# A change to a kernel

A Trainium2 kernel in raw Bass. Each change is traced through the code before it is run; then its result is given, and at the end why.

## The inputs

The reference program's inputs, by name, type and shape:

~~~text
x: float32 [50000, 128]
src: int32 [25000]
dst: int32 [25000]
edge_attr_64: float32 [25000, 64]
edge_weight: float32 [25000]
L0_gnn_W1: float32 [128, 128]
L0_gnn_b1: float32 [128]
L0_gnn_W2: float32 [128, 128]
L0_gnn_b2: float32 [128]
L1_gnn_Wqk: float32 [128, 128]
L1_gnn_bqk: float32 [128]
L1_gnn_Wv: float32 [128, 128]
L1_gnn_bv: float32 [128]
L1_gnn_Wo: float32 [128, 128]
L1_gnn_bo: float32 [128]
L1_gnn_gamma: float32 [128]
L1_gnn_beta: float32 [128]
L2_gnn_We1: float32 [320, 32]
L2_gnn_be1: float32 [32]
L2_gnn_We2: float32 [32, 128]
L2_gnn_be2: float32 [128]
L2_gnn_Wn1: float32 [256, 64]
L2_gnn_bn1: float32 [64]
L2_gnn_Wn2: float32 [64, 128]
L2_gnn_bn2: float32 [128]
L3_gnn_W: float32 [128, 128]
L3_gnn_b: float32 [128]
L3_gnn_gamma: float32 [128]
L3_gnn_beta: float32 [128]
~~~

## The kernel

This version passes the check below. Parts that the changes do not touch are left out, as marked.

~~~python
import math
from contextlib import ExitStack, contextmanager
import concourse.bass as bass
from concourse import mybir
F32 = mybir.dt.float32
BF16 = mybir.dt.bfloat16
F16 = mybir.dt.float16
I32 = mybir.dt.int32
ALU = mybir.AluOpType
ACT = mybir.ActivationFunctionType
AX_X = mybir.AxisListType.X
P = 128
D = 128
# ... lines 14 to 17 left out
NT = 200
EP = NT * P
# ... lines 20 to 23 left out
NH = 52
NTP = NH * G
# ... lines 26 to 30 left out
TW = 132
# ... lines 32 to 47 left out
def pipeline(eng, n, parts, slots=2):
# ... lines 49 to 51 left out
    def step(k):
        for part, lag, more in parts:
            if 0 <= k - lag < n + more:
                part(k - lag, (k - lag) % slots)
    for k in range(deep):
        step(k)
    with eng.Fori(0, looped - slots + 1, slots) as i:
        for k in range(deep, deep + slots):
            for part, lag, _ in parts:
                part(i + (k - lag), (k - lag) % slots)
    for k in range(deep + looped, max(n + lag + more for _, lag, more in parts)):
        step(k)
def unrolled(n, parts, slots):
    parts = [(p + (0,))[:3] for p in parts]
    for k in range(max(n + lag + more for _, lag, more in parts)):
        for part, lag, more in parts:
            if 0 <= k - lag < n + more:
                part(k - lag, (k - lag) % slots)
def bounded(eng, count, *parts):
    with eng.Fori(0, count - 1, 2) as i:
        for part in parts:
            part(i, 0)
            part(i + 1, 1)
def bounded_from(eng, first, count, *parts):
    with eng.Fori(first, count - 1, 2) as i:
        for part in parts:
            part(i, 0)
            part(i + 1, 1)
# ... lines 80 to 99 left out
def build(nc, t, debug):
    root = ExitStack()
    with root:
# ... lines 103 to 111 left out
        first_d = dram("first_d", (EP,))
        x2_d = dram("x2_d", (NN + EP, D))
        x3_d = dram("x3_d", (NN + EP, D))
        v_d = dram("v_d", (NN, TW))
# ... lines 116 to 154 left out
        urow = sb("urow", [1, 2 * TW])
        R = {n: sb("r_" + n, [P, D]) for n in ("b1", "b2", "bo", "bvo", "gamma", "beta", "bgamma", "bbeta", "b3")}
        C = {n: sb("c_" + n, [P, 1]) for n in ("be1", "be2", "bn1", "bqk", "bv")}
# ... lines 158 to 160 left out
        bank = [root.enter_context(nc.psum_tensor(f"bank{i}", [P, 512], F32)) for i in range(8)]
# ... lines 162 to 169 left out
        def load_carry(eng, g, s):
            return eng.dma_start(carry[P - 1:P, s % 4, :, :].rearrange("a j e -> a (j e)"),
                                 first_d[bass.ds(g * (G * P), G * P)].rearrange("(a e) -> a e", a=1))
# ... lines 173 to 175 left out
        def summing_parts(dve, st, tmp, root, rs, nb, link, mixed, rooted, inverted, scaled):
# ... lines 177 to 190 left out
            def weighting(columns, factor, weighted, late):
                def part(g, s):
                    at = (s + late) % rs.shape[1]
                    dve.wait_ge(inverted, g + late + 1)
                    nc.vector.tensor_tensor(rs[:, at, columns], rs[:, at, columns], factor(g, s), ALU.mult).then_inc(weighted, 1)
                return part
# ... lines 197 to 201 left out
        def rooting(act, tmp, root, mixed, rooted):
            def part(k, s):
# ... lines 204 to 206 left out
            return part
# ... lines 208 to 214 left out
        with phase() as c:
# ... lines 216 to 219 left out
            rowsF = sb("rowsF", [NT // 2, 4, 2, P], F32, c)
            wq, wv, wo, wqT, wvT = (sb(f"ld_{n}", [P, D], F32, c) for n in ("q", "v", "o", "qT", "vT"))
            tmpF, nextF = (sb(n, [P, NT], F32, c) for n in ("tmpF", "nextF"))
            tmpI = sb("tmpI", [P, NT], I32, c)
            split = {n: sb("sp_" + n, [P, NTP], F32, c) for n in ("hs", "ls", "hl", "hd", "ld")}
            cnt = sb("cnt", [P, 1], F32, c)
            before = sb("before", [NT // 2, 2], I32, c)
            beforeF = sb("beforeF", [NT // 2, 2], F32, c)
            firsts = sb("firsts", [NT // 2, 2, P], F32, c)
# ... lines 229 to 237 left out
            last_low = sb("last_low", [P, NT], F32, c)
            bc, bcd, bcs = (sb(n, [P, 2, G * P], F32, c) for n in ("bc", "bcd", "bcs"))
            ix = sb("ix", [P, 2, G], I32, c)
            er, h = (sb(n, [P, 2, G, D], F32, c) for n in ("er", "h"))
            mask, combine = (sb(n, [P, 2, G, G * P], F32, c) for n in ("mask", "combine"))
            st = sb("st", [P, 2, G, 6], F32, c)
            tmp = sb("tmp", [P, 2, 3, G], F32, c)
            neg, root, rs, nb = (sb(n, [P, 2, G], F32, c) for n in ("neg", "root", "rs", "nb"))
            in_group = sb("in_group", [P, 2, G], F32, c)
            counts = sb("counts", [P, NT], F32, c)
            sumT, sumTL = (sb(n, [P, 2, G * P], F32, c) for n in ("sumT", "sumTL"))
            edgesT = sb("edgesT", [P, 2, 64], F32, c)
            edge_cols = sb("edge_cols", [P, 2, P], F32, c)
            across = sb("across", [P, D + 2], F32, c)
            reach = sb("reach", [P, 2, G * P], F32, c)
            he = sb("he", [P, 2, G, D], F32, c)
            binv = sb("binv", [P, 2, G], F32, c)
            add = sb("add", [P, 2, G, D], F32, c)
            junk = sb("junk", [P, G * P], F32, c)
            later = sb("later", [P, 3, G], F32, c)
            to = sb("to", [P, 2, G], I32, c)
            to_all = sb("to_all", [P, NT], I32, c)
            dump = sb("dump", [P, G], F32, c)
            ms = sb("ms", [P, 2, G, 8], F32, c)
            dinv = sb("dinv", [P, NT], F32, c)
            last_cols = sb("last_cols", [P, 2 * G], F32, c)
            weight = [W["W1"], W["W2"]]
            loads, zeroed, zero_ready, vec, columns_ps, columns_in, weights_ps, act_link, rows_out, x_copied, \
                hot_ready, lows_ready, hot_used, deg_ready, root_ready, totals_ready, offsets_ps, meta_ready, meta_out, \
                groups_ready, cols_ready, cols_ps, set_up, firsts_ready = (sem(n) for n in (
                    "loads", "zeroed", "zero_ready", "vec", "columns_ps", "columns_in", "weights_ps", "act_link", "rows_out",
                    "x_copied", "hot_ready", "lows_ready", "hot_used", "deg_ready", "root_ready", "totals_ready", "offsets_ps",
                    "meta_ready", "meta_out", "groups_ready", "cols_ready", "cols_ps", "set_up", "firsts_ready"))
            ms_in = [sem(f"ms_in{s}") for s in range(2)]
            q = [{n: sem(f"c{conv}_{n}") for n in (
                "ix_ready", "stats_link", "mixed", "rooted", "inverted", "scaled", "row_link", "h_ready", "mask_ready",
                "sums_ps", "sums_in", "across_ps", "across_in", "reach_ready", "he_ps", "count_link", "binv_ready", "he_ready",
                "combine_ready", "comb_ps", "later_link", "to_ready", "add_ready", "added", "landed", "last_cols_ready",
                "last_ps", "last_in")} for conv in range(2)]
            er_in, bc_in, sums_out, sums_back, bcd_in, bcs_in = (
# ... lines 278 to 283 stand in the diff
                    enumerate(("src", "dst", "next_dst"))]
            plan += [(before[:, 1:2], as_col(t["dst"][(NT // 2) * P - 1:EP - 1:P])),
                     (before[1:NT // 2, 0:1], as_col(t["dst"][P - 1:(NT // 2) * P - 1:P])),
                     (before[0:1, 0:1], as_col(t["next_dst"][EP - 1:EP]))]
            plan += [(K[:, :], t["consts"][:, 0:K_COLS]), (K0[:, :], t["consts"][:, K_COLS:K_COLS + Z_COLS])]
            plan += [(rowsF[:, 3, :, :], t["edge_weight"].rearrange("(a r p) -> r a p", a=2, p=P))]
            plan += [(wq[:, :], t["L1_gnn_Wqk"]), (wv[:, :], t["L1_gnn_Wv"]), (wo[:, :], t["L1_gnn_Wo"]),
                     (W["W1"][:, :], t["L0_gnn_W1"]), (W["W2"][:, :], t["L0_gnn_W2"]), (W["W3"][:, :], t["L3_gnn_W"]),
                     (W["We1a"][:, 0:32], t["L2_gnn_We1"][0:D, :]), (W["We1b"][:, 0:32], t["L2_gnn_We1"][D:2 * D, :]),
                     (W["We1c"][0:64, 0:32], t["L2_gnn_We1"][2 * D:2 * D + 64, :]), (W["We2"][0:32, :], t["L2_gnn_We2"]),
                     (W["Wn1a"][:, 0:64], t["L2_gnn_Wn1"][0:D, :]), (W["Wn1b"][:, 0:64], t["L2_gnn_Wn1"][D:2 * D, :]),
                     (W["Wn2"][0:64, :], t["L2_gnn_Wn2"]),
                     (W["Wn2"][64:65, :], t["L2_gnn_bn2"].rearrange("(a n) -> a n", a=1)),
                     (C["be1"][0:32, :], as_col(t["L2_gnn_be1"])), (C["be2"][:, :], as_col(t["L2_gnn_be2"])),
                     (C["bn1"][0:64, :], as_col(t["L2_gnn_bn1"])), (C["bqk"][:, :], as_col(t["L1_gnn_bqk"])),
                     (C["bv"][:, :], as_col(t["L1_gnn_bv"])),
                     (wb[0:1, :], t["L3_gnn_b"].rearrange("(a n) -> a n", a=1)),
                     (wb[1:2, :], t["consts"][0:1, K_ROW1:K_ROW1 + P])]
            plan += [(R[dst][:, :], t[n].partition_broadcast(P)) for dst, n in
                     (("b1", "L0_gnn_b1"), ("b2", "L0_gnn_b2"), ("bo", "L1_gnn_bo"), ("gamma", "L1_gnn_gamma"),
                      ("beta", "L1_gnn_beta"), ("bgamma", "L3_gnn_gamma"), ("bbeta", "L3_gnn_beta"), ("b3", "L3_gnn_b"))]
            with nc.Block() as block:
                @block.sync
                def _(sp):
                    for dst, src in plan:
                        sp.dma_start(dst, src, allow_slow_non_contiguous=True).then_inc(loads, 16)
# ... lines 310 to 323 stand in the diff
                            sp.wait_ge(e["mask_ready"], g + 1)
                            sp.dma_start(bc[:, s, :], dst_d[bass.ds(g * (G * P), G * P)].partition_broadcast(P)).then_inc(
                                bc_in[conv][s], 16)
                        def store_sums(g, s):
                            sp.wait_ge(e["sums_in"], g + 3)
# ... lines 329 to 334 stand in the diff
                                sp.dma_start(sum1_d[k * P * 28:(k + 1) * P * 28, :].rearrange("(p r) f -> p (r f)", p=P),
                                              zero_rows[:, 0:28 * D]).then_inc(zeroed, 16)
                            sp.dma_start(sum1_d[NN:NN + G * P, :].rearrange("(p r) f -> p (r f)", p=P), zero_rows[:, 0:G * D]).then_inc(
                                zeroed, 16)
                            sp.wait_ge(meta_ready, 1)
                            sp.dma_start(meta_d.rearrange("(p l) m -> p (l m)", p=NHI),
                                         meta[:, :, :].rearrange("p l m -> p (l m)")).then_inc(meta_out, 16)
                        for s in range(2):
                            hold("sp", sp, sums_out[conv][s], n * 8 + 16)
                        def load_back(g, s):
                            sp.wait_ge(e["he_ps"], g + 1)
                            sp.dma_start(sumTL[:, s, :], sum_d[bass.ds(g * P, P), :]).then_inc(sums_back[conv][s], 16)
                            sp.wait_ge(e["reach_ready"], g + 1)
                            sp.dma_start(bcd[:, s, :], dst_d[bass.ds(g * (G * P), G * P)].partition_broadcast(P)).then_inc(
                                bcd_in[conv][s], 16)
                            sp.wait_ge(e["combine_ready"], g + 1)
                            sp.dma_start(bcs[:, s, :], src_d[bass.ds(g * (G * P), G * P)].partition_broadcast(P)).then_inc(
                                bcs_in[conv][s], 16)
                        bounded(sp, n, load_back)
                    stages(0)
                    stages(1)
# ... lines 356 to 361 stand in the diff
                    nc.gpsimd.memset(eps[:, :], EPS).then_inc(zero_ready, 1)
                    nc.gpsimd.memset(combine[:, :, :, :], 0.0).then_inc(zero_ready, 1)
                    nc.gpsimd.memset(high_rows[:, :, :], 1.0).then_inc(zero_ready, 1)
                    nc.gpsimd.memset(carry[:, :, :, :], 0.0).then_inc(zero_ready, 1)
                    pool.wait_ge(groups_ready, 1)
                    n = groups_of_low(pool)
                    def stages(conv):
                        e = q[conv]
                        def gathers(g, s):
                            pool.wait_ge(e["h_ready"], g + 1)
                            nc.gpsimd.tensor_copy(ix[:, s, :], srcI[:, bass.ds(g * G, G)]).then_inc(e["ix_ready"], 1)
                            hold("pool", pool, e["ix_ready"], g + 1)
                            for j in range(G):
                                gather(pool, er[:, s, j, :], t["x"] if conv == 0 else sum1_d, ix[:, s, j:j + 1], er_in[conv][s])
                                if conv == 1:
                                    gather(pool, ms[:, s, j, :], meta_d, ix[:, s, j:j + 1], ms_in[s])
                        if conv == 1:
                            pool.wait_ge(meta_out, 16)
                        bounded(pool, n, gathers)
                        if conv == 0:
                            pool.wait_ge(zeroed, 16 * (NN // (P * 28) + 1))
                        else:
                            pool.wait_ge(x_copied, 16 * (NX // COPY))
                        def scatter(g, s):
                            if conv == 1:
                                nc.gpsimd.tensor_copy(to[:, s, :], to_all[:, bass.ds(g * G, G)]).then_inc(e["to_ready"], 1)
                            hold("pool", pool, e["to_ready"], g + 1)
                            hold("pool", pool, e["add_ready"], g + 3)
                            for j in range(G):
                                pool.indirect_dma_start(out=sum1_d if conv == 0 else x1_d,
                                                        out_offset=bass.IndirectOffsetOnAxis(ap=to[:, s, j:j + 1], axis=0),
                                                        in_=add[:, s, j, :], in_offset=None,
                                                        compute_op=ALU.add).then_inc(e["added"], 16)
                            pool.wait_ge(e["added"], g * (16 * G) + 16 * G)
                            pool.sem_inc(e["landed"], 1)
                        pool.sem_inc(e["landed"], 2)
                        bounded(pool, n, scatter)
                    stages(0)
                    stages(1)
                @block.tensor
                def _(pe):
                    pe.wait_ge(loads, 16 * len(plan))
                    nc.tensor.transpose(bank[4][:, 0:D], wq[:, :], ident)
                    nc.tensor.transpose(bank[4][:, D:2 * D], wv[:, :], ident).then_inc(weights_ps, 1)
# ... lines 406 to 412 stand in the diff
                    nc.tensor.matmul(bank[5][:, 0:D], wqT[:, :], wqT[:, :], start=True, stop=True)
                    nc.tensor.matmul(bank[5][:, D:D + 1], wqT[:, :], C["bqk"][:, :], start=True, stop=True)
                    nc.tensor.matmul(bank[6][0:1, 0:D], C["bqk"][:, :], wqT[:, :], start=True, stop=True)
                    nc.tensor.matmul(bank[6][0:1, D:D + 1], C["bqk"][:, :], C["bqk"][:, :], start=True, stop=True)
                    nc.tensor.matmul(bank[7][:, 0:D], wvT[:, :], wo[:, :], start=True, stop=True)
                    nc.tensor.matmul(bank[7][:, D:2 * D], C["bv"][:, :].to_broadcast([P, P]), wo[:, :], start=True,
                                     stop=True).then_inc(weights_ps, 1)
                    pe.wait_ge(cols_ready, 1)
                    nc.tensor.matmul(bank[4][:, 0:1], ones, cnt[:, :], start=True, stop=True)
                    nc.tensor.matmul(bank[4][:, 1:2], edge_cols[:, 0, :], ones[:, 0:1], start=True, stop=True).then_inc(cols_ps, 1)
                    pe.wait_ge(groups_ready, 1)
                    n = groups_of_low(pe)
                    pe.sem_inc(hot_used, 2)
                    pe.wait_ge(set_up, 1)
                    def histogram(g, s, of_low=False):
                        pe.wait_ge(hot_ready, g + 1)
                        pe.wait_ge(lows_ready, g + 1)
                        for j in range(G):
                            nc.tensor.matmul(bank[0][0:NHI, :], hot[:, s, j, 0:NHI], lows[:, s, 0, j, :], start=False, stop=False,
                                             skip_group_check=True)
                            if of_low:
                                nc.tensor.matmul(bank[1][0:NHI, :], hot[:, s, j, 2 * NHI:], lows[:, s, 0, j, :], start=False,
                                                 stop=False, skip_group_check=True)
                            last = nc.tensor.matmul(bank[2][0:NHI, :], hot[:, s, j, NHI:2 * NHI], lows[:, s, 1, j, :], start=False,
                                                    stop=False, skip_group_check=True)
                        last.then_inc(hot_used, 1)
                    def stages(conv):
                        e = q[conv]
                        pe.sem_inc(e["sums_ps"], 2)
                        pe.sem_inc(e["he_ps"], 2)
                        pe.sem_inc(e["comb_ps"], 2)
                        def sums(g, s):
                            if conv == 0:
                                histogram(g, s, True)
                            pe.wait_ge(e["h_ready"], g + 3)
                            pe.wait_ge(e["mask_ready"], g + 3)
                            pe.wait_ge(e["sums_in"], g + 1)
                            for k in range(G):
                                last = nc.tensor.matmul(group_sums[s][:, :], h[:, s, k, :], mask[:, s, k, :], start=k == 0,
                                                        stop=k == G - 1)
                            last.then_inc(e["sums_ps"], 1)
                        bounded(pe, n, sums)
                        if conv == 0:
                            bounded_from(pe, n, NH, histogram)
                            pe.wait_ge(totals_ready, 1)
                            nc.tensor.matmul(bank[5][0:NHI, 0:1], K0[0:NHI, Z_AFTER:Z_AFTER + NHI], totals[:, :], start=True,
                                             stop=True).then_inc(offsets_ps, 1)
                        pe.wait_ge(e["sums_in"], n + 2)
                        if conv == 0:
                            pe.wait_ge(cols_ready, 2)
                            nc.tensor.matmul(side[:, D:D + 1], edge_cols[:, 1, :], ones[:, 0:1], start=True, stop=True)
                        nc.tensor.matmul(side[:, 0:D], edgesT[:, :, :].rearrange("p b r -> p (b r)"), weight[conv][:, :], start=True,
                                         stop=True).then_inc(e["across_ps"], 1)
                        pe.wait_ge(e["across_in"], 1)
                        def hyperedges(g, s):
                            pe.wait_ge(e["reach_ready"], g + 3)
                            hold("pe", pe, sums_back[conv][s], pre_count(g, s, 1))
                            pe.wait_ge(e["he_ready"], g + 1)
                            for j in range(G):
                                at, tile = (j % 2) * TW, slice(j * P, (j + 1) * P)
                                nc.tensor.matmul(he_bank[j // 2][:, at:at + D + 1], reach[:, s, tile], across[:, 0:D + 1], start=True,
                                                 stop=False)
                                last = nc.tensor.matmul(he_bank[j // 2][:, at:at + D], sumTL[:, s, tile], weight[conv][:, :],
                                                        start=False, stop=True)
                            last.then_inc(e["he_ps"], 1)
                        def combined(g, s):
                            pe.wait_ge(e["he_ready"], g + 2)
                            pe.wait_ge(e["combine_ready"], g + 3)
                            pe.wait_ge(e["add_ready"], g + 1)
                            for j in range(G):
                                for k in range(j + 1):
                                    last = nc.tensor.matmul(comb_bank[s][:, j * P:(j + 1) * P], combine[:, s, k, j * P:(j + 1) * P],
                                                            he[:, s, k, :], start=k == 0, stop=k == j)
                            last.then_inc(e["comb_ps"], 1)
                        lagged(pe, n, hyperedges, combined)
                        pe.wait_ge(e["last_cols_ready"], 1)
                        for s in range(2):
                            for k in range(G):
                                last = nc.tensor.matmul(side[:, 256:256 + D],
                                                        last_cols[:, s * G + k:s * G + k + 1].to_broadcast([P, P]), he[:, s, k, :],
                                                        start=s + k == 0, stop=s + k == G)
                        last.then_inc(e["last_ps"], 1)
                    stages(0)
                    stages(1)
                @block.scalar
                def _(act):
                    act.preload_act_table(ACT.Sqrt)
                    act.wait_ge(weights_ps, 1)
                    nc.scalar.activation(wqT[:, :], bank[4][:, 0:D], ACT.Copy)
                    nc.scalar.activation(wvT[:, :], bank[4][:, D:2 * D], ACT.Copy).then_inc(act_link, 1)
                    act.wait_ge(weights_ps, 2)
                    nc.scalar.activation(Wscore[:, :], bank[5][:, 0:D + 1], ACT.Copy)
                    for j in range(2):
                        nc.scalar.activation(urow[:, j * TW:j * TW + D + 1], bank[6][0:1, 0:D + 1], ACT.Copy)
                    nc.scalar.activation(W["Wvo"][:, :], bank[7][:, 0:D], ACT.Copy).then_inc(act_link, 1)
                    act.wait_ge(zero_ready, 2)
                    act.wait_ge(groups_ready, 1)
                    n = groups_of_low(act)
                    act.wait_ge(set_up, 1)
                    def signs(g, s):
                        hold("act", act, hot_used, g + 1)
                        for j in range(G):
                            last = nc.scalar.activation(lows[:, s, 0, j, :], iota[:, :], ACT.Sign,
                                                        bias=split["ls"][:, bass.ds(g * G + j, 1)])
                        last.then_inc(lows_ready, 1)
                    def stages(conv):
                        e = q[conv]
                        act.sem_inc(e["h_ready"], 2)
                        act.sem_inc(e["sums_in"], 2)
                        act.sem_inc(e["he_ready"], 1)
                        act.sem_inc(e["add_ready"], 2)
                        def relus(g, s):
                            if conv == 0:
                                signs(g, s)
                                act.wait_ge(e["mixed"], g + 1)
                                nc.scalar.activation(root[:, s, :], tmp[:, s, 2, :], ACT.Sqrt, bias=eps[:, :],
                                                     scale=1.0 / D).then_inc(e["rooted"], 1)
                            act.wait_ge(e["scaled"], g + 1)
                            act.wait_ge(e["sums_ps"], g + 1)
                            if conv == 0:
                                for j in range(G):
                                    last = nc.scalar.activation(h[:, s, j, :], er[:, s, j, :], ACT.Relu, bias=nb[:, s, j:j + 1],
                                                                scale=rs[:, s, j:j + 1])
                            else:
                                last = nc.scalar.activation(h[:, s, :, :], er[:, s, :, :], ACT.Relu)
                            last.then_inc(e["h_ready"], 1)
                        def sums(g, s):
                            act.wait_ge(e["sums_ps"], g + 3)
                            hold("act", act, sums_out[conv][s], (g - s) * 8 + 16)
                            nc.scalar.activation(edgesT[:, 0, bass.ds(g, 1)], group_sums[s][:, 0:1], ACT.Copy)
                            nc.scalar.activation(edgesT[:, 1, bass.ds(g, 1)], group_sums[s][:, G * P - 1:G * P], ACT.Copy)
                            nc.scalar.activation(sumT[:, s, :], group_sums[s][:, :], ACT.Copy).then_inc(e["sums_in"], 1)
                        lagged(act, n, relus, sums)
                        if conv == 0:
                            for k in range(NX // COPY):
                                act.dma_start(x1_d[k * COPY:(k + 1) * COPY, :].rearrange("(p r) f -> p (r f)", p=P),
                                              t["x"][k * COPY:(k + 1) * COPY, :].rearrange("(p r) f -> p (r f)", p=P)).then_inc(x_copied, 16)
                            bounded_from(act, n, NH, signs)
                            act.wait_ge(deg_ready, 1)
                            nc.scalar.activation(a["root"][:, :], a["w"][:, :], ACT.Sqrt).then_inc(root_ready, 1)
                        def rows_of_edges(g, s):
                            act.wait_ge(e["binv_ready"], g + 1)
                            act.wait_ge(e["comb_ps"], g + 1)
                            for j in range(G):
                                last = nc.scalar.activation(he[:, s, j, :], he_bank[j // 2][:, (j % 2) * TW:(j % 2) * TW + D], ACT.Copy,
                                                            scale=binv[:, s, j:j + 1])
                            last.then_inc(e["he_ready"], 1)
                        def additions(g, s):
                            act.wait_ge(e["comb_ps"], g + 3)
                            hold("act", act, e["landed"], g + 1)
                            if conv == 0:
                                last = nc.scalar.activation(add[:, s, :, :], comb_bank[s][:, :].rearrange("p (j f) -> p j f", j=G),
                                                            ACT.Copy)
                            else:
                                for j in range(G):
                                    last = nc.scalar.activation(add[:, s, j, :], comb_bank[s][:, j * P:(j + 1) * P], ACT.Copy,
                                                                scale=dinv[:, bass.ds(g * G + j, 1)])
                            last.then_inc(e["add_ready"], 1)
                        lagged(act, n, rows_of_edges, additions)
                    stages(0)
                    stages(1)
                @block.vector
                def _(dve):
                    count = [0]
                    def link(ins):
# ... lines 578 to 591 stand in the diff
                    link(nc.vector.tensor_copy(srcI[:, :], srcF[:, :]))
                    link(nc.vector.tensor_copy(dstI[:, :], dstF[:, 1:NT + 1]))
                    dve.wait_ge(cols_ps, 1)
                    link(nc.vector.tensor_copy(across[:, D + 1:D + 2], bank[4][:, 1:2]))
                    link(nc.vector.tensor_scalar(cnt[:, :], bank[4][:, 0:1], float(LOW_STEP + 1), float(LOW_STEP - 1), ALU.max, ALU.add))
                    link(nc.vector.tensor_copy(low_groups[:, :], cnt[:, :]))
                    link(nc.vector.tensor_single_scalar(low_groups[:, :], low_groups[:, :], 10, ALU.arith_shift_right))
                    link(nc.vector.tensor_copy(cnt[:, :], low_groups[:, :]))
                    link(nc.vector.tensor_scalar(cnt[:, :], cnt[:, :], 2.0, None, ALU.mult))
# ... lines 601 to 614 stand in the diff
                        link(nc.vector.tensor_single_scalar(tmpI[:, :], whole[:, :], NLO - 1, ALU.bitwise_and))
                        link(nc.vector.tensor_copy(split[lo][:, 0:NT], tmpI[:, :]))
                    link(nc.vector.tensor_scalar(split["ls"][:, 0:NT], split["ls"][:, 0:NT], -1.0, 0.5, ALU.mult, ALU.add))
                    link(nc.vector.tensor_scalar(split["hl"][:, 0:NT], split["hs"][:, 0:NT], 1.0, None, ALU.add))
                    link(nc.vector.tensor_tensor(split["hl"][:, 0:NT], split["hl"][:, 0:NT], low[:, :], ALU.mult))
                    link(nc.vector.tensor_scalar(split["hl"][:, 0:NT], split["hl"][:, 0:NT], -1.0, None, ALU.add))
                    dve.sem_inc(set_up, 1)
                    link(nc.vector.tensor_tensor(seg_end[:, :], dstF[:, 1:NT + 1], nextF[:, :], ALU.not_equal))
                    link(nc.vector.tensor_scalar(last_low[:, :], dstF[:, 1:NT + 1], float(HEDGES - 1), None, ALU.is_equal))
                    link(nc.vector.tensor_tensor(last_low[:, :], last_low[:, :], seg_end[:, :], ALU.mult))
                    link(nc.vector.tensor_scalar(tmpF[:, :], edge_no, float(NN), None, ALU.add))
                    link(nc.vector.tensor_tensor(nextF[:, :], dstF[:, 1:NT + 1], tmpF[:, :], ALU.subtract))
                    link(nc.vector.tensor_tensor(nextF[:, :], nextF[:, :], seg_end[:, :], ALU.mult))
                    link(nc.vector.tensor_tensor(nextF[:, :], nextF[:, :], tmpF[:, :], ALU.add))
                    link(nc.vector.tensor_copy(out_row[:, :], nextF[:, :]))
                    link(nc.vector.tensor_copy(dump[:, :], tmpF[:, 0:G]))
                    link(nc.vector.tensor_scalar(tmpF[:, :], dstF[:, 1:NT + 1], float(N), None, ALU.is_lt))
                    link(nc.vector.tensor_tensor(seg_end[:, :], seg_end[:, :], tmpF[:, :], ALU.mult))
                    link(nc.vector.tensor_copy(beforeF[:, :], before[:, :]))
                    for k in range(2):
                        link(nc.vector.tensor_scalar(firsts[:, k, :], rowsF[:, 1, k, :], beforeF[:, k:k + 1], None, ALU.is_equal))
                    dve.sem_inc(firsts_ready, 1)
                    dve.wait_ge(act_link, 2)
                    link(nc.vector.tensor_tensor(R["bvo"][:, :], bank[7][:, D:2 * D], R["bo"][:, :], ALU.add))
                    def histogram(g, s, of_low=False):
                        dve.wait_ge(hot_used, g + 1)
                        for j in range(G):
                            at = bass.ds(g * G + j, 1)
                            for k, hi in enumerate(("hs", "hd", "hl") if of_low else ("hs", "hd")):
                                nc.vector.tensor_scalar(hot[:, s, j, k * NHI:(k + 1) * NHI], iota[:, 0:NHI], split[hi][:, at], None,
                                                        ALU.is_equal)
                            last = nc.vector.tensor_scalar(lows[:, s, 1, j, :], iota[:, :], split["ld"][:, at], None, ALU.is_equal)
                        last.then_inc(hot_ready, 1)
                    def finalize():
                        node = a["node"] = a["x"]
                        dve.wait_ge(hot_used, NH + 2)
                        for k, name in ((0, "s"), (1, "h")):
                            link(nc.vector.tensor_copy(a["z"][:, 1:NLO + 1], bank[k][0:NHI, :]))
                            link(nc.vector.tensor_scalar(a["z"][:, 0:1], a["z"][:, NLO:NLO + 1], -1.0, None, ALU.mult))
                            link(nc.vector.tensor_tensor(deg[name][:, :], a["z"][:, 1:NLO + 1], a["z"][:, 0:NLO], ALU.subtract))
# ... lines 655 to 703 left out
                    def stages(conv):
# ... lines 705 to 742 left out
                        def masks(g, s):
# ... lines 744 to 761 left out
                            if conv == 0:
                                dve.wait_ge(e["mask_ready"], g + 3)
                                nc.vector.tensor_copy(counts[:, bass.ds(g * G, G)], in_group[:, s, :])
                                scales(g, s)
                        bounded(dve, n, masks)
                        if conv == 0:
                            bounded_from(dve, n, NH, histogram)
                            link(nc.vector.tensor_scalar(edge_cols[:, 1, 0:NGE], counts[:, 0:NT:G], first_row, None, ALU.mult))
                            link(nc.vector.tensor_scalar(edge_cols[:, 1, 64:64 + NGE], counts[:, G - 1:NT:G], last_row, None, ALU.mult))
# ... lines 771 to 776 left out
                        def reached(g, s):
# ... lines 778 to 807 left out
                            for b in range(2):
                                last = nc.vector.tensor_tensor(
                                    binv[:, s, 2 * b:2 * b + 2], he_bank[b][:, D:D + TW + 1:TW],
                                    counts[:, bass.ds(g * G + 2 * b, 2)], ALU.add)
# ... lines 812 to 826 left out
        S = 4
        def slot_count(g, s, dmas):
            return (g - s) * (16 // S * dmas) + 16 * dmas
        with phase() as c:
# ... lines 831 to 845 left out
            with nc.Block() as block:
# ... lines 847 to 886 left out
                def _(act):
                    act.preload_act_table(ACT.Sqrt)
                    act.wait_ge(set_up, 1)
                    def of(g, s):
                        hold("act", act, row_ready, g + 1)
                        nc.scalar.activation(of_group[:, s, :], last_bias[:, :], ACT.Copy,
                                             scale=pick[:, bass.ds(g, 1)]).then_inc(of_ready, 1)
                    def tails(g, s):
                        act.wait_ge(rows_in[s], (g - s) * 4 + 32)
                        nc.scalar.activation(T[:, s, :, D:HW], mt[:, s, :, :], ACT.Copy).then_inc(tail_ready, 1)
# ... lines 897 to 916 left out
        with phase() as c:
# ... lines 918 to 933 left out
            sums = sb("sums", [P, 4, G, TW], F32, c)
# ... lines 935 to 953 left out
            with nc.Block() as block:
# ... lines 955 to 996 left out
                def _(dve):
# ... lines 998 to 1012 left out
                    def scores(g, s):
                        dve.wait_ge(r_ps, g + 1)
                        for j in range(G):
                            last = nc.vector.scalar_tensor_tensor(
                                out=junk[:, j, :], in0=rp[j // 2][:, (j % 2) * TW:(j % 2) * TW + D + 1], scalar=float(D) ** -0.5,
# ... lines 1018 to 1080 left out
                def _(act):
                    act.preload_act_table(ACT.Sqrt)
                    act.wait_ge(set_up, 1)
                    def weigh(g, s):
                        act.wait_ge(e_ready, g + 1)
                        for j in range(G):
                            last = nc.scalar.activation(xs[:, s, j, 0:D + 1], xs[:, s, j, 0:D + 1], ACT.Copy,
                                                        scale=e[:, s, j:j + 1])
                        last.then_inc(weighted, 1)
                    def hdT_copy(g, s):
                        act.wait_ge(hdT_ps, g + 1)
                        nc.scalar.activation(hdT[:, s % 2, :], hdT_p[:, :], ACT.Copy).then_inc(hdT_in, 1)
                    def total(j):
                        def part(g, s):
                            act.wait_ge(sum_ps, g * G + j + 1)
                            nc.scalar.activation(sums[:, s % 4, j, 0:D + 1], sum_p[:, 0:D + 1], ACT.Copy).then_inc(sum_in, 1)
                        return part
                    def attT_copy(g, s):
                        act.wait_ge(attT_ps, g + 1)
                        nc.scalar.activation(attT[:, s % 2, :], attT_p[:, :], ACT.Copy).then_inc(attT_in, 1)
# ... lines 1101 to 1109 left out
                    def nodes_normed(half):
                        def part(g, s):
# ... lines 1112 to 1116 left out
                        return part
# ... lines 1118 to 1121 left out
                def _(pe):
# ... lines 1123 to 1128 left out
                    def product(g, s):
                        pe.wait_ge(score_ready, g + 1)
                        pe.wait_ge(hdT_in, g + 1)
                        for j in range(G):
                            out = rp[j // 2][:, (j % 2) * TW:(j % 2) * TW + D + 1]
                            nc.tensor.matmul(out, hdT[:, s % 2, j * P:(j + 1) * P], Wscore[:, :], start=True, stop=False)
                            last = nc.tensor.matmul(out, ones[0:1, :], urow[:, 0:D + 1], start=False, stop=True)
                        last.then_inc(r_ps, 1)
                    def total(j):
                        def part(g, s):
# ... lines 1139 to 1147 left out
                        return part
# ... lines 1149 to 1162 left out
        with phase() as c:
# ... lines 1164 to 1183 left out
            nv = sb("nv", [P, 4, B, TW], F32, c)
# ... lines 1185 to 1206 left out
            with nc.Block() as block:
# ... lines 1208 to 1221 left out
                def _(sp):
# ... lines 1223 to 1247 left out
                    def store_v(g, s):
                        sp.wait_ge(nv_ready, g + 5)
                        sp.dma_start(chunk_of(r_d, g, D, TW), nv[:, s % 4, :, :]).then_inc(nv_stored[s % 4], 16)
                        sp.dma_start(chunk_of(v_d, g, 0, TW), nv[:, s % 4, :, :]).then_inc(nv_stored[s % 4], 16)
# ... lines 1252 to 1258 left out
                def _(dve):
                    nc.vector.memset(nhid[64:65, :, :], 1.0)
                    nc.vector.memset(nv[:, :, :, D + 2:TW], 0.0)
# ... lines 1262 to 1337 left out
                def _(act):
# ... lines 1339 to 1347 left out
                    def hsT_copy(g, s):
                        act.wait_ge(hT_ps, g + 1)
                        nc.scalar.activation(hsT[:, s % 2, :], hs_p[:, :], ACT.Copy).then_inc(hsT_in, 1)
                    def hidden(g, s):
                        act.wait_ge(hid_ps, g + 1)
                        nc.scalar.activation(hid[:, s % 2, :], hid_p[0:32, :], ACT.Relu, bias=C["be1"][0:32, :]).then_inc(hid_in, 1)
                    def message(g, s):
                        act.wait_ge(msg_ps, g + 1)
                        nc.scalar.activation(msg[:, s % 2, :], msg_p[:, :], ACT.Relu, bias=C["be2"][:, :]).then_inc(msg_in, 1)
                    def nhidden(g, s):
                        act.wait_ge(nhid_ps, g + 1)
                        nc.scalar.activation(nhid[0:64, s % 2, :], nhid_p[0:64, :], ACT.Relu, bias=C["bn1"][0:64, :]).then_inc(nhid_in, 1)
# ... lines 1360 to 1363 left out
                    def total(j):
                        def part(g, s):
                            act.wait_ge(sum_ps, g * G + j + 1)
                            nc.scalar.activation(sums[:, s % 4, j, :], sum_p[:, 0:D], ACT.Copy).then_inc(sum_in, 1)
                        return part
# ... lines 1369 to 1388 left out
                def _(pe):
# ... lines 1390 to 1418 left out
                    def total(j):
                        def part(g, s):
# ... lines 1421 to 1428 left out
                        return part
                    pipeline(pe, NGE, [(total(0), 6), (nhidden, 5), (total(1), 6), (hidden, 4), (total(2), 6),
                                       (nmessage, 5), (message, 4), (total(3), 6), (transposes, 3)], S8)
        with phase() as c:
            S8 = 8
            xs = sb("xs", [P, S8, G, TW], F32, c)
            rd = sb("rd", [P, S8, G, RW], F32, c)
            B = 2 * G
            nv = sb("nv", [P, 4, B, TW], F32, c)
# ... lines 1438 to 1444 left out
            sums = sb("sums", [P, 4, G, TW], F32, c)
# ... lines 1446 to 1458 left out
            with nc.Block() as block:
# ... lines 1460 to 1497 left out
                def _(dve):
                    nc.vector.memset(bank[7][:, :], 0.0)
                    nc.vector.memset(xs[:, :, :, D:TW], 1.0)
# ... lines 1501 to 1544 left out
                def _(act):
                    act.preload_act_table(ACT.Sqrt)
                    act.wait_ge(set_up, 1)
                    def total(j):
                        def part(g, s):
                            act.wait_ge(sum_ps, g * G + j + 1)
                            nc.scalar.activation(sums[:, s % 4, j, 0:D + 1], sum_p[:, 0:D + 1], ACT.Copy).then_inc(sum_in, 1)
                        return part
# ... lines 1553 to 1564 left out
                def _(pe):
# ... lines 1566 to 1570 left out
                    def total(j):
                        def part(g, s):
# ... lines 1573 to 1581 left out
                        return part
                    def moments(j):
                        def part(g, s):
# ... lines 1585 to 1592 left out
                        return part
                    def node_moments(j):
                        def part(g, s):
# ... lines 1596 to 1602 left out
                        return part
# ... lines 1604 to 1656 left out
        with phase() as c:
# ... lines 1658 to 1665 left out
            with nc.Block() as block:
# ... lines 1667 to 1690 left out
                def _(act):
                    act.preload_act_table(ACT.Copy)
                    def to_sbuf(g, s):
                        act.wait_ge(wT_ps, g + 1)
                        nc.scalar.activation(wT[:, s, :], bank[s % 2][:, :], ACT.Copy).then_inc(wT_in, 1)
# ... lines 1696 to 1702 left out
                def _(dve):
                    dve.sem_inc(y_used, 2)
                    def part(g, s):
# ... lines 1706 to 1717 left out
                    pipeline(dve, NGN, [(part, 0)], S8)
# ... lines 1719 to 1742 left out
def kernel(**inputs):
# ... lines 1744 to 1755 left out
    arrays["dst"] = padded(inputs["dst"], EP, N)
    arrays["next_dst"] = padded(arrays["dst"][1:], EP, N + 1)
# ... lines 1758 to 1765 left out
~~~

## The check

Each version is built for the chip and then run in the instruction-level simulator with its race detector on. The run must end, and the outputs must be finite and agree with the reference within bounds. A version can fail by a data race, a semaphore race, a deadlock, NaN or inf, wrong values, a read of memory that it has not written, or a refusal by the build. The simulator fills memory that was never written with NaN and refuses most reads of bytes that still belong to an earlier tile.

## Change 1, to the kernel above

~~~diff
--- before.py
+++ after.py
@@ -278,6 +278,7 @@
                 [[sem(f"c{conv}_{n}{s}") for s in range(2)] for conv in range(2)]
                 for n in ("er_in", "bc_in", "sums_out", "sums_back", "bcd_in", "bcs_in"))
             group_sums, he_bank, comb_bank, side = [bank[3], bank[4]], [bank[3], bank[4]], [bank[5], bank[6]], bank[7]
+            columns = [bank[3][:, 0:NT], bank[3][:, 256:256 + NT], bank[6][:, 256:256 + NT], bank[7][:, 256:256 + NT]]
             def as_col(ap):
                 return ap.rearrange("(n a) -> n a", a=1)
             plan = [(rows[:, k, :, :], t[n].rearrange("(a r p) -> r a p", a=2, p=P)) for k, n in
@@ -310,14 +311,12 @@
                     sp.wait_ge(columns_in, 1)
                     for k, table in ((0, src_d), (1, dst_d)):
                         sp.dma_start(table.rearrange("(a r p) -> r a p", a=2, p=P), rowsF[:, k, :, :]).then_inc(rows_out, 16)
-                    sp.wait_ge(firsts_ready, 1)
-                    sp.dma_start(first_d.rearrange("(a r p) -> r a p", a=2, p=P), firsts[:, :, :]).then_inc(rows_out, 16)
                     sp.wait_ge(groups_ready, 1)
                     n = groups_of_low(sp)
                     for s in range(2):
                         for conv in range(2):
                             sp.sem_inc(sums_out[conv][s], 16)
-                    sp.wait_ge(rows_out, 48)
+                    sp.wait_ge(rows_out, 32)
                     def stages(conv):
                         e = q[conv]
                         def load_bc(g, s):
@@ -329,6 +328,8 @@
                             sp.dma_start(sum_d[bass.ds(g * P, P), :], sumT[:, s, :]).then_inc(sums_out[conv][s], 16)
                         lagged_by_two(sp, n, load_bc, store_sums)
                         if conv == 0:
+                            sp.wait_ge(firsts_ready, 1)
+                            sp.dma_start(first_d.rearrange("(a r p) -> r a p", a=2, p=P), firsts[:, :, :]).then_inc(rows_out, 16)
                             zero_rows = combine[:, :, :, :].rearrange("p s k e -> p (s k e)")
                             sp.wait_ge(zero_ready, 2)
                             for k in range(NN // (P * 28)):
@@ -356,6 +357,7 @@
                     sp.wait_ge(zeroed, 16 * (NN // (P * 28) + 1))
                     sp.wait_ge(x_copied, 16 * (NX // COPY))
                     sp.wait_ge(meta_out, 16)
+                    sp.wait_ge(rows_out, 48)
                 @block.gpsimd
                 def _(pool):
                     nc.gpsimd.memset(base[:, :], math.e)
@@ -406,7 +408,7 @@
                     pe.wait_ge(columns_in, 1)
                     for k in range(4):
                         for b in range(2):
-                            last = nc.tensor.transpose(bank[k][:, b * (NT // 2):(b + 1) * (NT // 2)], rowsF[:, k, b, :],
+                            last = nc.tensor.transpose(columns[k][:, b * (NT // 2):(b + 1) * (NT // 2)], rowsF[:, k, b, :],
                                                        K[0:NT // 2, K_ID:K_ID + NT // 2])
                     last.then_inc(columns_ps, 1)
                     pe.wait_ge(act_link, 1)
@@ -578,14 +580,20 @@
                         count[0] += 1
                         ins.then_inc(vec, 1)
                         dve.wait_ge(vec, count[0])
+                    for k in range(3):
+                        nc.vector.memset(bank[k][:, :], 0.0)
+                    for part in split.values():
+                        nc.vector.memset(part[:, NT:NTP], -1.0)
+                    nc.vector.memset(edgesT[:, :, :], 0.0)
+                    nc.vector.memset(counts[:, :], 0.0)
+                    link(nc.vector.memset(edge_cols[:, :, :], 0.0))
                     dve.wait_ge(loads, 16 * len(plan))
                     nc.vector.tensor_copy(rowsF[:, 0:3, :, :], rows[:, :, :, :]).then_inc(columns_in, 1)
                     dve.wait_ge(columns_ps, 1)
                     for k, dst in enumerate((srcF[:, :], dstF[:, 1:NT + 1], nextF[:, :], ew[:, :])):
-                        link(nc.vector.tensor_copy(dst, bank[k][:, 0:NT]))
+                        link(nc.vector.tensor_copy(dst, columns[k]))
                     link(nc.vector.tensor_scalar(low[:, :], dstF[:, 1:NT + 1], float(HEDGES), None, ALU.is_lt))
                     link(nc.vector.tensor_reduce(cnt[:, :], low[:, :], AX_X, ALU.add))
-                    link(nc.vector.memset(edge_cols[:, :, :], 0.0))
                     link(nc.vector.tensor_scalar(edge_cols[:, 0, 0:NGE], dstF[:, 1:NT + 1:G], first_row, None, ALU.mult))
                     nc.vector.tensor_scalar(edge_cols[:, 0, 64:64 + NGE], dstF[:, G:NT + 1:G], last_row, None, ALU.mult).then_inc(
                         cols_ready, 1)
@@ -601,14 +609,8 @@
                     link(nc.vector.tensor_copy(low_groups[:, :], cnt[:, :]))
                     dve.sem_inc(groups_ready, 1)
                     n = groups_of_low(dve)
-                    for k in range(3):
-                        link(nc.vector.memset(bank[k][:, :], 0.0))
                     link(nc.vector.memset(dstF[:, 0:1], -1.0))
-                    link(nc.vector.memset(edgesT[:, :, :], 0.0))
-                    link(nc.vector.memset(counts[:, :], 0.0))
                     link(nc.vector.tensor_copy(iota[:, :], K0[:, Z_IOTA:Z_IOTA + NLO]))
-                    for part in split.values():
-                        link(nc.vector.memset(part[:, NT:NTP], -1.0))
                     for whole, hi, lo in ((srcI, "hs", "ls"), (dstI, "hd", "ld")):
                         link(nc.vector.tensor_single_scalar(tmpI[:, :], whole[:, :], LO_BITS, ALU.arith_shift_right))
                         link(nc.vector.tensor_copy(split[hi][:, 0:NT], tmpI[:, :]))
~~~

### Trace

1. The diff, hunk by hunk.
- Hunk 1 adds `columns`: bank 3 columns 0:200 and 256:456, bank 6 columns 256:456, bank 7 columns 256:456 (NT = 200).
- Hunk 2 removes the `firsts_ready` wait and the `first_d` store from the head of SP; the `rows_out` wait drops from 48 to 32.
- Hunk 3 puts that wait and store after `lagged_by_two` for conv 0.
- Hunk 4 adds `sp.wait_ge(rows_out, 48)` at the end of SP.
- Hunk 5 sends the eight PE transposes to `columns[k]` instead of `bank[k]`.
- Hunk 6 moves the memsets of banks 0 to 2, `split[:, NT:NTP]`, `edgesT`, `counts` and `edge_cols` to the top of DVE, only the last one linked; the copies read `columns[k]`.
- Hunk 7 removes those memsets from their old place, all but the `edge_cols` one, whose old line hunk 6 removes.

2. Shapes and legality. Each transpose writes 100 fp32 columns: k=0 bank 3 at 0:100 and 100:200, k=1 bank 3 at 256:356 and 356:456, k=2 bank 6 and k=3 bank 7 at the same 256:456. The largest end is 456 of 512, and all starts are 4-byte aligned. DVE copies read exactly the 200 columns written. Two destinations share bank 3, but nothing accumulates there: clearing bits leaves data, as the Trainium skill, "PSUM — Partial Sum Buffer", states.

3. `rows_out`. Increments: `src_d` store 16, `dst_d` store 16, `first_d` store 16. The wait for 32 stands before the third store is issued on the same queue, so only the first two can meet it; `load_bc` reads `dst_d` after both landed. The final wait for 48 needs all three. `first_d` is read by `load_carry`, which does not appear in the printed part of this phase; the wait for 48 puts the store's completion before SP leaves the block. `firsts_ready` is raised by DVE before its stage loops with no wait on SP's later work, so the moved wait forms no cycle.

4. The moved memsets. Are the unlinked ones complete before use? `link` on the `edge_cols` memset makes DVE wait for `vec`, and the Vector queue is strict FIFO. Later DVE accesses (`edge_cols[:, 0, 0:NGE]`, `split[hi][:, 0:NT]`, `counts`) follow many links. PE's `histogram` on banks 0 to 2 follows `pe.wait_ge(set_up, 1)`, ACT's `signs` and `edgesT` writes follow `act.wait_ge(set_up, 1)`, and `set_up` is raised after the links. PE no longer writes banks 0 to 2 before the histogram, so early zeros survive; the seed is zero, which is right whether the written bits are set or clear. PE's early transposes into bank 4 touch none of these banks.

5. Bank 3. DVE reads both pieces after `dve.wait_ge(columns_ps, 1)`, which hangs on the last transpose; matmuls complete in program order. The next PE write is `group_sums[0]` in `sums`, after `groups_ready` and `set_up`, both raised after the linked copies. Ordered.

6. Banks 6 and 7, the PE side. PE order as printed:
- the eight transposes, `last.then_inc(columns_ps, 1)`;
- `pe.wait_ge(act_link, 1)`;
- matmuls into `bank[5]`, then `bank[6][0:1, 0:D]`, `bank[6][0:1, D:D + 1]`, `bank[7][:, 0:D]`, `bank[7][:, D:2 * D]` with `then_inc(weights_ps, 1)`;
- only then `pe.wait_ge(cols_ready, 1)`.

`act_link` reaches 1 when ACT has copied `wqT` and `wvT` out of bank 4, which depends on `weights_ps` 1 alone. It carries nothing from DVE's copies out of `columns`.

7. Banks 6 and 7, the DVE side. After `columns_ps` reaches 1, DVE runs four linked copies: `srcF` from bank 3, `dstF` from bank 3, `nextF` from bank 6 columns 256:456, `ew` from bank 7 columns 256:456, all 128 partitions. The first signal DVE sends to PE afterwards is `cols_ready`, which PE awaits only after the six matmuls. Does any wait separate the copy of `nextF` from the matmul into `bank[6][0:1, 0:D]`, or the copy of `ew` from the matmuls into `bank[7]`? None in the printed lines. Both streams are released at the same point: PE proceeds straight after its transposes, DVE at `columns_ps`.

8. Do the bytes overlap? Bank 6: PE writes partition 0, columns 0:129; DVE reads 256:456. Bank 7: PE writes 0:256; DVE reads 256:456. Disjoint columns, so no value is overwritten, and `start=True` clears only bits. The bank and quadrant are shared, though: quadrant 0 of bank 6, all four quadrants of bank 7. The Trainium skill, "PSUM — Partial Sum Buffer", states that two engines on one bank and quadrant at once collide even at different addresses, that readers then mostly get wrong data, and that guarding must go by bank and quadrant. Before the change DVE read banks 0 to 3 while PE wrote 5 to 7, so this pair did not exist.

9. ACT on the same banks. After `act.wait_ge(weights_ps, 2)` ACT reads `bank[6][0:1, 0:D + 1]` twice and `bank[7][:, 0:D]`. That wait depends on PE only. These reads are likewise unordered against DVE's third and fourth copies; the same page counts a ScalarE read against a VectorE read as a collision. With six short fp32 matmuls on one side and four linked 200-column copies on the other, the windows lie close in time.

10. Remaining uses. `link(... R["bvo"], bank[7][:, D:2 * D] ...)` follows `dve.wait_ge(act_link, 2)`, unchanged. `comb_bank[1]` (bank 6) and `side` (bank 7, including 256:384) are written in `stages`, after `set_up`, so the copies out of `columns` are complete by then. `firsts` is written once, before `firsts_ready`, and its later DMA read meets no further printed writer.

11. Weighing. Semaphore counts close, no cycle appears, every read byte has a writer, and the moved memsets are ordered through the links, `cols_ready` and `set_up`. One fault remains: PE's writes into banks 6 and 7, and ACT's reads of them, have no ordering against DVE's copies of `nextF` and `ew` from the same banks and quadrants. The missing order holds on every schedule and comes at the start of the first phase. The bytes are disjoint, so a detector working purely by byte would let it through; one that follows the bank rule reports it. The forecast is a PSUM bank conflict.

Verdict before the run: it fails with a data race (chance of passing: 22 in 100).

### Result

The version failed with a data race.

~~~text
PsumBankConflict: PSUM bank conflict (core 0): DVE READ(bank6) and the earlier PE WRITE(bank6) both use PSUM bank 6, partitions 0-31, and nothing orders them: the earlier instruction is PE instruction #14 and engine DVE is only synchronized with PE instructions through #10.
Prior Instruction I-668 :  PE Matmult out=[dt.float32@bank6_set+128:[[512, 1], [1, 1]]] in=[dt.float32@c_bqk_0_set:[[1, 128], [1, 1]], dt.float32@c_bqk_0_set:[[1, 128], [1, 1]]] start_tensor_calc=True stop_tensor_calc=True tile_size=(128, 32) tile_position=(0, 0) 
Current Instruction I-1689 : DVE TensorCopy wait:S[vec_1]>=3 out=[dt.float32@nextF_1_set:[[200, 128], [1, 200]]] in=[dt.float32@bank6_set+256:[[512, 128], [1, 200]]]  update:S[vec_1]++1
~~~

## Trying a fix

Steps 6 to 8 found it: DVE's `nextF` read at bank6+256 and PE #14, the `bank[6][0:1, D:D + 1]` matmul, are unordered; DVE knows PE through #10, the last transpose. PE must wait for `vec` 5, after `ew`; that covers bank 7 and step 9's ACT reads too.

~~~diff
--- before.py
+++ after.py
@@ -415,4 +415,5 @@
                     nc.tensor.matmul(bank[5][:, 0:D], wqT[:, :], wqT[:, :], start=True, stop=True)
                     nc.tensor.matmul(bank[5][:, D:D + 1], wqT[:, :], C["bqk"][:, :], start=True, stop=True)
+                    pe.wait_ge(vec, 5)
                     nc.tensor.matmul(bank[6][0:1, 0:D], C["bqk"][:, :], wqT[:, :], start=True, stop=True)
                     nc.tensor.matmul(bank[6][0:1, D:D + 1], C["bqk"][:, :], C["bqk"][:, :], start=True, stop=True)
~~~

The linked memset makes `vec` 1 and the four copies make it 5, so PE enters banks 6 and 7 after both reads; ACT follows through `weights_ps`. Later links are ordered after the counted ones. No cycle forms, since the copies need only `loads` and `columns_ps`. The remaining risk is the histogram on banks 0 to 2, where no PE write now precedes `start=False`, and the left-out reader of `first_d`. Both look smaller than the cured fault. Chance of passing: 87 in 100.

The patched version passed the check.

The pass confirms that waiting for `vec` 5 orders the reported pair and leaves no other fault that the simulator finds; the patched version was not run on a chip. The patch cures the fault and keeps every hunk of the change. It gives up the overlap of PE's last four set-up matmuls with DVE's copies. `vec` 4 would do before bank 6, with `vec` 5 only before bank 7.

## Why change 1 failed

The rule comes from the Trainium skill, "PSUM — Partial Sum Buffer": two engines on one bank and quadrant need ordering whatever the addresses. Before the change DVE copied from banks 0 to 3, which the set-up matmuls never touch. By that page a chip is harmed when the accesses overlap in time: a collision error and mostly wrong read data (not run).

The trace in hindsight. Steps 6 to 8 decided it: `act_link` carries nothing from DVE, `cols_ready` comes too late, and quadrant 0 of bank 6 is shared at disjoint columns.

Step 11's doubt is settled: the detector follows bank and quadrant, not bytes. The further pairs, bank 7 against the `ew` copy (step 8) and ACT's reads against DVE's copies (step 9), were not reported; the patched version orders both. Step 3 rested on left-out lines for the callers of `load_carry`; the patched version keeps the moved `first_d` store, the `rows_out` counts and the early memsets, and it passes with them, though no run tested these hunks alone.

To carry over. When a change moves a PSUM result into unused columns of another bank, list every engine's access to that bank and quadrant that could still overlap the result's writes or reads, and find the wait that orders each pair of accesses from different engines. Disjoint columns do not close the check.
